# A change to a kernel

A Trainium2 kernel in raw Bass. Each change is traced through the code before it is run; then its result is given, and at the end why.

## The inputs

The reference program's inputs, by name, type and shape:

~~~text
x: float32 [4, 512, 256]
ctx_1024: float32 [4, 1601, 256]
L0_attn_Wq: float32 [256, 256]
L0_attn_Wk: float32 [256, 256]
L0_attn_Wv: float32 [256, 256]
L0_attn_conv_q: float32 [256, 4]
L0_attn_conv_k: float32 [256, 4]
L0_attn_conv_v: float32 [256, 4]
L0_attn_Wb: float32 [256, 4]
L0_attn_fir_s: float32 [256, 3]
L0_attn_fir_m: float32 [256, 15]
L0_attn_fir_l: float32 [256, 64]
L0_attn_gW1: float32 [5376, 512]
L0_attn_gb1: float32 [512]
L0_attn_gW2: float32 [512, 20]
L0_attn_gb2: float32 [20]
L0_attn_log_tau: float32 [4]
L0_attn_eps_logit: float32 [4, 5]
L0_attn_norm_w: float32 [64]
L0_attn_Wo: float32 [256, 256]
L0_xattn_Wk: float32 [256, 256]
L0_xattn_Wv: float32 [256, 256]
L0_xattn_bv: float32 [256]
L0_xattn_Wq: float32 [256, 256]
L0_xattn_bq: float32 [256]
L0_xattn_Wo: float32 [256, 256]
L0_xattn_bo: float32 [256]
L0_ffn_w_gate: int32 [768, 256]
L0_ffn_w_up: int32 [768, 256]
L0_ffn_w_down: int32 [256, 768]
~~~

## The kernel

This version passes the check below. Parts that the changes do not touch are left out, as marked.

~~~python
from contextlib import ExitStack
import concourse.bass as bass
from concourse import mybir
F32 = mybir.dt.float32
I32 = mybir.dt.int32
ALU = mybir.AluOpType
ACT = mybir.ActivationFunctionType
AX = mybir.AxisListType
P = 128
NB, L, D, H = 4, 512, 256, 4
DV = D // H
CT = D // P
TOK = NB * L
TILES = TOK // P
TPB = L // P
C = 32
# ... lines 17 to 19 left out
CONV_K = 4
FIRS = (3, 15, 64)
NF = len(FIRS)
HALO = 64
WIN = HALO + C
NPATH = 5
NKIND = 4
HF = 2 * D
S_CTX = 1601
# ... lines 29 to 32 left out
def sl(buf, p0, n, off, *dims):
    pitch = buf.ap[0][0]
    return bass.AP(buf.tensor, buf.offset + p0 * pitch + off, [[pitch, n]] + [[s, c] for s, c in dims])
def dr(x, off, *dims):
    return bass.AP(x.tensor, off, [[s, c] for s, c in dims])
def phase_one_order():
    steps = [(n, 0, "project", n) for n in range(6 * NB + 1)]
# ... lines 40 to 46 left out
def build(nc, a, out):
    with ExitStack() as ctx:
        WORDS = 53200
        arena = ctx.enter_context(nc.sbuf_tensor("arena", [P, WORDS], F32))
        ps = ctx.enter_context(nc.psum_tensor("ps", [P, 8, 512], F32))
        psv = ps[:, :, :].rearrange("p b n -> p (b n)")
        def sem(name):
            return ctx.enter_context(nc.semaphore(name))
        def at(start, n):
            assert start + n <= WORDS
            return arena[:, start:start + n]
        def bank(i, p0, n, off, *dims):
            return sl(psv, p0, n, 512 * i + off, *dims)
        ident = at(0, 128)
# ... lines 61 to 63 left out
        conv_w = at(388, CT * 3 * CONV_K)
        beta = at(416, TILES * H)
# ... lines 66 to 73 left out
        xT = at(31232, CT * TOK)
        o_tok = xT
        w_in = at(35328, CT * 3 * D)
        w_beta = at(36864, CT * H)
# ... lines 78 to 91 left out
        s_const = sem("s_const")
        s_par = sem("s_par")
        s_x = [sem(f"s_x{b}") for b in range(NB)]
        s_win = sem("s_win")
        zeroed = sem("zeroed")
        beta_mm, beta_ready = sem("beta_mm"), sem("beta_ready")
        projected, tap_first, tap_step, conv_done, silu_done = (
            sem("projected"), sem("tap_first"), sem("tap_step"), sem("conv_done"), sem("silu_done"))
# ... lines 100 to 126 left out
        xT2 = at(27136, CT * TOK)
        st = at(640, C * 40)
        w2_sb = at(1920, 4 * 20)
        b1_col, gb2_row, tau_in, tau_inv = at(2000, 4), at(2004, 10), at(2014, 2), at(2016, 2)
        eps_row, eps_keep, tau_t, nw_col = at(2018, 10), at(2028, 2), at(2030, 4), at(2034, 1)
        sqt = at(2112, C * P)
        hT = at(6656, 4 * TOK)
        statsT = at(14848, TOK)
        w1_s = at(16896, HF)
        w1_x = at(17408, CT * HF)
        lT = at(18432, TOK)
        pr, lg, mx, sm, rs, r64 = at(640, 320), at(960, 320), at(1280, 64), at(1344, 64), at(1408, 64), at(1472, 64)
        mix = sl(fir, 0, P, 2 * C * P, (1, C * P))
# ... lines 140 to 149 stand in the diff
        w_g, w_u, w_d = at(47616, 1536), at(49152, 1536), at(50688, 1536)
        bv_rep = at(52224, CT * P)
# ... lines 152 to 156 left out
        ctx_t = at(13312, 2 * CT * S_CTX)
        pT = at(19716, 13 * L)
        bn6, mv, rstd = at(388, 6), at(400, 32), at(432, 16)
        bqk, bq_col, bo_row = at(448, 2), at(450, 2), at(5120, 256)
# ... lines 161 to 169 stand in the diff
        par_act, par_dve = sem("par_act"), sem("par_dve")
        sq_ready, stat_abs, stat_sq, st_norm, st_ready = (
            sem("sq_ready"), sem("stat_abs"), sem("stat_sq"), sem("st_norm"), sem("st_ready"))
        statsT_zero, st_mm, st_act, st_dve = sem("statsT_zero"), sem("st_mm"), sem("st_act"), sem("st_dve")
        w1s_mm, w1s_ready, hid_mm, hid_act = sem("w1s_mm"), sem("w1s_ready"), sem("hid_mm"), sem("hid_act")
        lT_mm, lT_dve, lg_mm, gate_step, exp_done, pr_ready = (
            sem("lT_mm"), sem("lT_dve"), sem("lg_mm"), sem("gate_step"), sem("exp_done"), sem("pr_ready"))
        mix_pool, mix_dve, mix_sq, mix_sum, mix_sqrt, on_ready = (
            sem("mix_pool"), sem("mix_dve"), sem("mix_sq"), sem("mix_sum"), sem("mix_sqrt"), sem("on_ready"))
        on_mm, on_act, on_dve = sem("on_mm"), sem("on_act"), sem("on_dve")
        x_in = [sem(f"x_in{b}") for b in range(NB)]
        wts_in, wo_in, int_in, int_done = sem("wts_in"), sem("wo_in"), sem("int_in"), sem("int_done")
        wo_scaled, wo_mm, res1, bn, agg, sqrt1, rstd1, x1_ready = (
            sem("wo_scaled"), sem("wo_mm"), sem("res1"), sem("bn"), sem("agg"), sem("sqrt1"), sem("rstd1"), sem("x1_ready"))
# ... lines 184 to 186 left out
        scored, maxed, neg_ready, exped = sem("scored"), sem("maxed"), sem("neg_ready"), sem("exped")
        p_mm, p_kept = [sem(f"p_mm{i}") for i in range(2)], [sem(f"p_kept{i}") for i in range(2)]
        full, free = [sem(f"bank_full{i}") for i in range(2)], [sem(f"bank_free{i}") for i in range(2)]
        inv_ready, res2, sqrt2, rstd2_ready, x2_ready = (
            sem("inv_ready"), sem("res2"), sem("sqrt2"), sem("rstd2_ready"), sem("x2_ready"))
# ... lines 192 to 198 stand in the diff
                if b < NB:
                    steps += [("qk", b, 0), ("qk", b, 1)]
                for r in range(TPB):
                    if b < NB:
                        steps.append(("scores", b, r))
                    if b:
                        steps += {0: [("post", b - 1, i) for i in range(TPB)],
                                  1: [("turn_x2", b - 1, 0), ("turn_x2", b - 1, 1)]
# ... lines 207 to 215 stand in the diff
        MISC = {step: i for i, step in enumerate(x for x in TAIL if x[0] not in ("scores", "turn_p"))}
        def misc(*step):
# ... lines 218 to 220 left out
        NPROJ = 6 * NB
        PROJ_V, PROJ_K, PROJ_Q = 0, 1, 2
        TPS = TILES // SETS
# ... lines 224 to 244 left out
        def fir_dst(n):
            return sl(fir, 0, P, 4 * n, (P, C), (C * P, NF), (1, 4))
        def fir_src(n):
            return bank(6 + n % 2, 0, P, (C - 1) * NF, (-NF, C), (1, NF), (C * NF, 4))
        def stats_dst(n, ct):
            return sl(statsT, DV * ct, 40, 4 * n, (1, 4), (C, BLK))
        def on_dst(n):
            return sl(onT, 0, P, 4 * n, (1, 4), (TOK, CT), (C, BLK))
        def on_src(n):
            return bank(n % 4, 0, P, 0, (P, 4), (DV, CT), (1, DV))
        def p_dst(r, g):
            return sl(pT, 0, P, 4 * g * L + r * P, (L, 4), (1, P))
# ... lines 257 to 269 stand in the diff
                sp.dma_start(sl(tau_in, *half, 0, (1, 2)), dr(a["log_tau"], 2 * ct, (0, DV), (1, 2))).then_inc(s_par, 16)
# ... lines 271 to 286 stand in the diff
                    for h in range(2):
                        sp.dma_start(dr(a["scr_a"], s * P * C * C + (h * QC + q) * C * C,
# ... lines 289 to 293 left out
                sp.dma_start(a_row, dr(a["scr_a"], s * P * C * C, (C * C, P), (1, C * C))).then_inc(a_in, 16)
                sp.wait_ge(solved, s + 1)
                sp.dma_start(dr(a["scr_u"], s * P * C * C, (C * C, P), (1, C * C)), u_row).then_inc(u_out, 16)
# ... lines 297 to 307 left out
            def load_taps(n):
                if n >= 3:
                    sp.wait_ge(fir_mm, n - 2)
                for ct in range(CT):
                    sp.dma_start(sl(taps_ring, 0, WIN, (n % 3) * 768 + ct * 384, (96, 4), (1, 96)),
                                 dr(a["taps"], (ct * P + 4 * n) * NF * (WIN + C - 1),
                                    (NF, WIN), (NF * (WIN + C - 1), 4), (1, C * NF))).then_inc(taps_in[n % 3], 16)
# ... lines 315 to 318 left out
            sp.wait_ge(win_mm, 1)
# ... lines 320 to 335 stand in the diff
            sp.dma_start(bv_col, a["xbv"]).then_inc(wts_in, 16)
            sp.wait_ge(mix_sum, 1)
            sp.dma_start(bo_row, dr(a["xbo"], 0, (0, P), (1, D))).then_inc(wts_in, 16)
            for t in range(0, TILES, TPB):
                sp.dma_start(sl(x1, 0, P, t * D, (D, TPB), (1, D)),
                             dr(a["x"], t * P * D, (D, P), (P * D, TPB), (1, D))).then_inc(x_in[t // TPB], 16)
            def load_ctx(b):
                n = S_CTX // P
# ... lines 344 to 351 left out
                sp.dma_start(sl(ctx_n, 0, P, (b % 2) * 13 * D, (D, n), (1, D)),
                             dr(a["ctx"], b * S_CTX * D, (D, P), (P * D, n), (1, D))).then_inc(ctx_in[b % 2], 16)
# ... lines 354 to 364 left out
            sp.wait_ge(stored, 16 * NB)
        @block.gpsimd
        def _(pool):
            pool.memset(sl(vT, 0, P, -HALO, (1, HALO)), 0.0).then_inc(zeroed, 1)
            pool.memset(bd, 0.0).then_inc(zeroed, 1)
            def normalise(b):
# ... lines 371 to 376 left out
                pool.tensor_tensor(sl(qn, 0, P, 0, (D, TPB), (DV, H), (1, DV)),
                                   sl(raw, 0, P, D, (2 * D, TPB), (DV, H), (1, DV)),
                                   sl(rn, 0, P, H, (8, TPB), (1, H), (0, DV)), ALU.mult).then_inc(qn_done, 1)
# ... lines 380 to 400 left out
            pool.wait_ge(gram_done, TILES)
            pool.wait_ge(silu_done, NPROJ)
            pool.wait_ge(wq_q, 2 * TILES)
# ... lines 404 to 409 left out
            pool.wait_ge(w_turned, TILES)
            pool.wait_ge(solved, SETS)
            pool.wait_ge(u_out, 16 * SETS)
            def load_w1(p):
                pool.dma_start(sl(w1_raw, 0, P, (p % 2) * 8 * HF, (1, 8 * HF)),
                               dr(a["gW1"], (D + p * 1024) * HF, (8 * HF, P), (1, 8 * HF))).then_inc(w1_in[p % 2], 16)
# ... lines 416 to 418 left out
            for p in range(NPATH):
                pool.wait_ge(w1_in[p % 2], 16 * (p // 2 + 1))
                r0 = (p % 2) * 8 * HF
                for n in (4, 2, 1):
# ... lines 423 to 426 left out
                    pool.tensor_tensor(y, x, sl(w1_raw, 0, P, r0 + n * HF, (1, n * HF)), ALU.add).then_inc(w1_add, 1)
# ... lines 428 to 434 left out
            pool.memset(sl(win, 0, HALO, 0, (BLK, CT * P), (BLK // NB, NB)), 0.0).then_inc(win_fixed, 1)
            pool.wait_ge(win_fixed, 1)
            pool.memset(sl(win, 0, C, 1, (BLK, CT * P), (BLK // NB, NB)), 0.0).then_inc(win_fixed, 1)
# ... lines 438 to 443 stand in the diff
                if p:
                    pool.wait_ge(mix_pool, p)
                x = sl(PATHS[p], 0, P, 0, (DV, 2 * C), (1, DV))
                pool.tensor_tensor(x, x, sl(pr, 0, P, p, (NPATH, 2 * C), (0, DV)), ALU.mult).then_inc(mix_pool, 1)
# ... lines 448 to 463 stand in the diff
                if b:
                    pool.wait_ge(x1_bias, b)
                x = sl(x1, 0, P, b * TPB * D, (D, TPB), (1, D))
                pool.tensor_tensor(x, x, sl(b_vo, 0, P, 0, (0, TPB), (1, D)), ALU.add).then_inc(x1_bias, 1)
        @block.scalar
        def _(act):
# ... lines 470 to 477 left out
            def project(n):
                if n < NPROJ:
                    b, j = divmod(n, 6)
                    proj, ct = divmod(j, 2)
# ... lines 482 to 484 left out
                    act.activation(y_of(n), bank(n % 2, 0, P, 0, (1, L)), ACT.Copy,
                                   scale=sl(conv_w, 0, P, ct * 12 + proj * CONV_K + CONV_K - 1, (1, 1))
                                   ).then_inc(tap_first, 1)
                if n:
# ... lines 489 to 494 stand in the diff
                    act.wait_ge(qn_done, b)
                act.activation(sl(raw, 0, P, r * 2 * D, (1, 2 * D)), bank(2, 0, P, 0, (1, 512)), ACT.Copy)
                if t:
                    act.wait_ge(ss_done, t)
                act.activation(sq, bank(2, 0, P, 0, (1, 512)), ACT.Square).then_inc(raw_done, 1)
# ... lines 500 to 504 left out
            def turn_back(t):
# ... lines 506 to 510 left out
                    act.wait_ge(zeroed, 2)
                act.activation(sl(knT, 0, P, (t % 2) * CT * P, (1, CT * P)), bank(4, 0, P, 0, (1, CT * P)), ACT.Copy)
# ... lines 513 to 520 stand in the diff
                elif kind == "turn":
                    turn(n)
# ... lines 523 to 526 left out
            for t in range(TILES + 1):
                if t < TILES and t % 2 == 0:
# ... lines 529 to 531 left out
                if t and t % 2 == 0:
                    act.wait_ge(w_turned, t)
                    act.activation(sl(wq, 0, P, (t - 1) * QC * 2 * C, (NCHUNK * 2 * C, CT), (2 * C, QC), (1, C)),
                                   bank(3, 0, P, 0, (P, CT), (C, QC), (1, C)), ACT.Copy).then_inc(w_act, 1)
            for n in range(STEPS):
                g, q = divmod(n, QC)
                for s in range(SETS):
                    act.wait_ge(o_mm[s], n + 1)
                    act.activation(sl(o_tok, C * q, C, (s * TPS + g) * D, (TPB * D, 2), (1, D)),
                                   bank(2 * s + n % 2, C, C, 0, (D, 2), (1, D)), ACT.Copy).then_inc(o_kept[s], 1)
            for n in range(0, 32, 2):
                act.wait_ge(win_mm, n + 1)
                act.activation(win_dst(n), bank(n % 4, 0, WIN, 0, (1, P), (P, 4)), ACT.Copy).then_inc(win_act, 1)
# ... lines 545 to 564 stand in the diff
            act.wait_ge(par_act, 1)
            act.activation(tau_t[:, 2:4], tau_inv, ACT.Ln, bias=1.0).then_inc(par_act, 1)
            act.activation(eps_row, eps_row, ACT.Sigmoid).then_inc(par_act, 1)
            act.wait_ge(statsT_zero, 1)
# ... lines 569 to 575 stand in the diff
                act.wait_ge(hid_mm, n + 1)
                act.activation(sl(hT, 0, P, m * TOK + b * L, (1, L)), bank(n % 4, 0, P, 0, (1, L)), ACT.Gelu,
# ... lines 578 to 580 left out
            act.wait_ge(mix_dve, 6)
            act.activation(sqt, mix, ACT.Square).then_inc(mix_sq, 1)
            act.wait_ge(mix_sum, 1)
            act.activation(rs, r64, ACT.Sqrt, bias=eps_col[:, 1:2], scale=1.0 / DV).then_inc(mix_sqrt, 1)
            for n in range(0, 8, 2):
                act.wait_ge(on_mm, n + 1)
                act.activation(on_dst(n), on_src(n), ACT.Copy).then_inc(on_act, 1)
# ... lines 588 to 591 left out
            for i, w in enumerate((w_qk, w_vo)):
                act.wait_ge(fold_mm, i + 1)
                act.activation(w, bank(6 + i, 0, P, 0, (1, 512)), ACT.Copy).then_inc(fold_done, 1)
            act.wait_ge(fold_mm, 3)
            act.activation(bqk, bank(4, 0, P, 0, (1, 2)), ACT.Copy).then_inc(fold_done, 1)
            for n in range(8):
                act.wait_ge(x1_mm, n + 1)
                act.activation(sl(x1T, 0, P, n * 256, (P, 2), (TOK, CT), (1, P)),
                               bank(n % 4, 0, P, 0, (256, 2), (P, CT), (1, P)), ACT.Copy).then_inc(x1T_act, 1)
# ... lines 601 to 605 left out
            for kind, b, i in TAIL:
# ... lines 607 to 618 left out
                elif kind == "turn_p":
                    n = TPB * b + i
                    for g in (0, 2):
                        act.wait_ge(p_mm[0], 2 * n + g // 2 + 1)
                        act.activation(p_dst(i, g), bank(4, 0, P, 0, (P, 4), (1, P)), ACT.Copy).then_inc(p_kept[0], 1)
                elif kind == "pv":
                    bk, done = filled(kind, b, i)
                    act.activation(sl(pcT, 0, P, i * L, (1, L)), bank(bk, 0, P, 0, (1, L)), ACT.Copy).then_inc(done, 1)
                elif kind == "turn_x2":
                    bk, done = filled(kind, b, i)
                    act.activation(sl(x2T, 0, P, i * 256, (P, 2), (L, CT), (1, P)),
                                   bank(bk, 0, P, 0, (256, 2), (P, CT), (1, P)), ACT.Copy).then_inc(done, 1)
# ... lines 631 to 637 left out
                if kind in ("post", "down") and i == TPB - 1:
                    k = 2 * b + (kind == "down")
                    act.wait_ge(agg, TILES + TPB * (k + 1))
                    act.activation(rstd2, sl(mv2, 0, P, 1, (2, TPB)), ACT.Sqrt, bias=eps_col[:, 1:2]).then_inc(sqrt2, 1)
        @block.tensor
        def _(pe):
            def betas():
                for b in range(NB):
                    pe.wait_ge(s_x[b], 16)
                for t in range(TILES):
                    for ct in range(CT):
                        last = pe.matmul(bank(7, 0, P, t * H, (1, H)), sl(xT, 0, P, ct * TOK + t * P, (1, P)),
                                         sl(w_beta, 0, P, ct * H, (1, H)), start=(ct == 0), stop=(ct == CT - 1))
                last.then_inc(beta_mm, 1)
            def project(n):
                if n >= NPROJ:
                    return
                b, j = divmod(n, 6)
                proj, ct = divmod(j, 2)
                if n >= 2:
                    pe.wait_ge(conv_done, n - 1)
                for k in range(CT):
                    last = pe.matmul(bank(n % 2, 0, P, 0, (1, L)),
                                     sl(w_in, 0, P, k * 3 * D + proj * D + ct * P, (1, P)),
                                     sl(xT, 0, P, k * TOK + b * L, (1, L)), start=(k == 0), stop=(k == CT - 1))
# ... lines 663 to 668 stand in the diff
                for kq in range(2):
                    for ct in range(CT):
                        last = pe.transpose(bank(2, 0, P, kq * D + ct * P, (1, P)),
                                            sl(qkT, 0, P, ((b % 2) * 2 + kq) * CT * L + ct * L + r * P, (1, P)), ident)
# ... lines 673 to 679 left out
            def turn_back(t):
# ... lines 681 to 686 left out
                for ct in range(CT):
# ... lines 688 to 690 left out
                    last = pe.transpose(bank(5, 0, P, ct * 256 + P, (1, P)),
                                        sl(qn, 0, P, r * D + ct * P, (1, P)), ident)
                last.then_inc(back_turned, 1)
            def gram(t):
# ... lines 695 to 697 left out
                    pe.wait_ge(gram_masked, QC * t)
                for ct in range(CT):
# ... lines 700 to 708 stand in the diff
                elif kind == "turn":
                    turn(n)
                elif kind == "turn_back":
                    if n == 0:
                        pe.wait_ge(beta_ready, 1)
# ... lines 714 to 716 left out
            def make_uw(t):
                s = t // TPS
                pe.wait_ge(u_in[s], 16 * QC)
                if t == 0:
                    pe.wait_ge(conv_done, NPROJ)
                    pe.wait_ge(raw_done, TILES)
                    pe.wait_ge(vb_done, TILES)
# ... lines 724 to 742 left out
            def scan_in(n, s):
                g, q = divmod(n, QC)
                if n == 0:
                    pe.wait_ge(w_act, TILES // 2)
                    pe.wait_ge(w_dve, TILES // 2)
                    pe.wait_ge(uw_act, TILES // 2)
                    pe.wait_ge(uw_dve, TILES // 2)
                    pe.wait_ge(wq_q, 2 * TILES)
                    pe.wait_ge(state_zero, 1)
                    pe.wait_ge(gram_masked, QC * TILES)
# ... lines 753 to 802 left out
            for n in range(24):
# ... lines 804 to 809 left out
                if k == 2:
                    pe.wait_ge(blk_act, 8)
                    pe.wait_ge(blk_dve, 8)
                for w in range(4):
# ... lines 814 to 817 left out
                    last = pe.transpose(bank(n % 4, 0, P, w * P, (1, P)), src, ident)
                last.then_inc(blk_mm, 1)
            pe.wait_ge(win_fixed, 2)
# ... lines 821 to 827 stand in the diff
                                         sl(win, 0, WIN, (ct * P + 4 * n + c) * BLK, (1, BLK)),
                                         sl(taps_ring, 0, WIN, (n % 3) * 768 + ct * 384 + c * 96, (1, 96)),
                                         start=True, stop=True, skip_group_check=True)
                last.then_inc(fir_mm, 1)
            pe.wait_ge(w1_add, 3 * NPATH)
            pe.wait_ge(gate_in, 48)
            for p in range(NPATH):
# ... lines 835 to 858 stand in the diff
                pe.wait_ge(hid_act, 4 * (b + 1))
                if b >= 2:
                    pe.wait_ge(lT_dve, b - 1)
                for m in range(4):
                    last = pe.matmul(bank(6 + b % 2, 0, 20, 0, (1, L)), sl(w2_sb, 0, P, m * 20, (1, 20)),
                                     sl(hT, 0, P, m * TOK + b * L, (1, L)), start=(m == 0), stop=(m == 3))
                last.then_inc(lT_mm, 1)
            pe.wait_ge(lT_dve, NB)
# ... lines 867 to 879 left out
            pe.wait_ge(wo_scaled, 1)
# ... lines 881 to 905 left out
            pe.wait_ge(res1, TILES)
# ... lines 907 to 922 left out
            for kind, b, i in TAIL:
# ... lines 924 to 931 left out
                elif kind == "scores":
# ... lines 933 to 941 left out
                    for c in range(4):
                        w = min(512, S_CTX - 512 * c)
                        for k in range(CT):
# ... lines 945 to 951 stand in the diff
                    for g in range(4):
# ... lines 953 to 985 left out
                elif kind in ("gate", "up"):
# ... lines 987 to 989 left out
                    pe.wait_ge(int_done, 3)
# ... lines 991 to 1002 left out
        def _(dve):
# ... lines 1004 to 1091 left out
            dve.wait_ge(s_const, 16 * 7)
            for t in range(TILES + 1):
                if t < TILES and t % 2 == 1:
                    dve.wait_ge(uw_mm, t + 1)
                    dve.tensor_copy(sl(vk, 0, P, t * 512, (D, 2), (DV, H), (1, DV)), bank(1, 0, P, 0, (DV, 2), (P, H), (1, DV))).then_inc(uw_dve, 1)
# ... lines 1097 to 1100 left out
            for n in range(STEPS):
# ... lines 1102 to 1110 left out
                for s in range(SETS):
                    dve.wait_ge(s_mm[s], n + 1)
                    dve.tensor_tensor(sl(state, 0, P, s * 512, (P, 4), (1, P)), bank(4 + s, 0, P, 0, (P, 4), (1, P)),
                                      sl(mask_heads, 0, P, 0, (0, 4), (1, P)), ALU.mult).then_inc(state_ready[s], 1)
            for n in range(1, 32, 2):
                dve.wait_ge(win_mm, n + 1)
                dve.tensor_copy(win_dst(n), bank(n % 4, 0, WIN, 0, (1, P), (P, 4))).then_inc(win_dve, 1)
# ... lines 1118 to 1143 stand in the diff
            dve.tensor_scalar(tau_t[:, 0:2], tau_in, -1.0, None, ALU.mult).then_inc(par_dve, 1)
            dve.wait_ge(par_dve, 1)
            dve.tensor_tensor(tau_t[:, 0:2], tau_t[:, 0:2], tau_in, ALU.max).then_inc(par_dve, 1)
            dve.wait_ge(par_act, 2)
            dve.tensor_scalar(tau_in, tau_in, 0.0, 0.5, ALU.max, ALU.add).then_inc(par_dve, 1)
            dve.wait_ge(par_dve, 3)
            dve.tensor_tensor(tau_in, tau_in, tau_t[:, 2:4], ALU.add).then_inc(par_dve, 1)
# ... lines 1151 to 1153 left out
            dve.tensor_copy(w1_s, bank(4, 0, P, 0, (1, HF))).then_inc(w1s_ready, 1)
            dve.wait_ge(statsT_zero, 1)
# ... lines 1156 to 1162 stand in the diff
            dve.wait_ge(par_dve, 6)
            dve.tensor_reduce(eps_keep, sl(eps_row, 0, P, 0, (NPATH, 2), (1, NPATH)), AX.X, ALU.add).then_inc(par_dve, 1)
            dve.wait_ge(par_dve, 7)
            dve.tensor_scalar(eps_keep, eps_keep, -1.0, 1.0, ALU.mult, ALU.add).then_inc(par_dve, 1)
            for b in range(NB):
# ... lines 1168 to 1170 left out
            dve.tensor_tensor(sl(lg, 0, P, 0, (10, C), (1, 10)), bank(5, 0, P, 0, (10, C), (1, 10)),
                              sl(gb2_row, 0, P, 0, (0, C), (1, 10)), ALU.add).then_inc(gate_step, 1)
# ... lines 1173 to 1175 left out
            dve.tensor_tensor(lg3, lg3, sl(tau_inv, 0, P, 0, (0, C), (1, 2), (0, NPATH)), ALU.mult).then_inc(gate_step, 1)
            dve.wait_ge(gate_step, 2)
            lg2 = sl(lg, 0, P, 0, (NPATH, 2 * C), (1, NPATH))
            dve.tensor_reduce(mx, lg2, AX.X, ALU.max).then_inc(mix_step, 1)
            dve.wait_ge(mix_step, 1)
            dve.tensor_tensor(lg2, lg2, sl(mx, 0, P, 0, (1, 2 * C), (0, NPATH)), ALU.subtract).then_inc(gate_step, 1)
            dve.wait_ge(exp_done, 1)
            pr2 = sl(pr, 0, P, 0, (NPATH, 2 * C), (1, NPATH))
            dve.tensor_reduce(sm, pr2, AX.X, ALU.add).then_inc(mix_step, 1)
# ... lines 1185 to 1187 left out
            dve.tensor_tensor(sl(rs, 0, P, 0, (2, C), (1, 2)), sl(rs, 0, P, 0, (2, C), (1, 2)),
                              sl(eps_keep, 0, P, 0, (0, C), (1, 2)), ALU.mult).then_inc(mix_step, 1)
            dve.wait_ge(mix_step, 4)
            dve.tensor_tensor(pr2, pr2, sl(rs, 0, P, 0, (1, 2 * C), (0, NPATH)), ALU.mult).then_inc(mix_step, 1)
            dve.wait_ge(mix_step, 5)
            dve.tensor_tensor(sl(pr, 0, P, 0, (10, C), (1, 10)), sl(pr, 0, P, 0, (10, C), (1, 10)),
                              sl(eps_row, 0, P, 0, (0, C), (1, 10)), ALU.add).then_inc(pr_ready, 1)
            dve.wait_ge(pr_ready, 1)
            for p in range(2, NPATH):
                x = sl(PATHS[p], 0, P, 0, (DV, 2 * C), (1, DV))
                dve.tensor_tensor(x, x, sl(pr, 0, P, p, (NPATH, 2 * C), (0, DV)), ALU.mult).then_inc(mix_dve, 1)
            for i, x in enumerate((o_blk, v_blk, PATHS[0])):
                dve.wait_ge(mix_dve, 3 + i)
                if i == 2:
                    dve.wait_ge(mix_pool, 3)
                dve.tensor_tensor(mix, mix, x, ALU.add).then_inc(mix_dve, 1)
            dve.wait_ge(mix_sq, 1)
            dve.tensor_reduce(r64, sl(sqt, 0, P, 0, (DV, 2 * C), (1, DV)), AX.X, ALU.add).then_inc(mix_sum, 1)
# ... lines 1206 to 1209 left out
            dve.tensor_tensor(x, x, sl(r64, 0, P, 0, (1, 2 * C), (0, DV)), ALU.mult).then_inc(on_ready, 1)
# ... lines 1211 to 1216 left out
            for t in range(TILES):
# ... lines 1218 to 1220 left out
                dve.tensor_tensor(x, x, bank(t % 4, 0, P, 0, (1, D)), ALU.add).then_inc(res1, 1)
# ... lines 1222 to 1238 left out
            dve.tensor_tensor(b_vo, bank(5, 0, P, 0, (1, D)), bo_row, ALU.add).then_inc(bvo_ready, 1)
# ... lines 1240 to 1243 left out
            def statistics(k, i, x):
                n = TPB * k + i
                dve.wait_ge(res2, n + 1)
                dve.wait_ge(agg, TILES + n)
# ... lines 1248 to 1250 left out
                dve.wait_ge(bn, TILES + n + 1)
                dve.bn_aggr(mv2[:, 2 * i:2 * i + 2], bn6).then_inc(agg, 1)
            def centre(k, src, dst, done):
# ... lines 1254 to 1256 left out
                for i in range(TPB):
                    dve.tensor_scalar(sl(dst, 0, P, i * D, (1, D)), sl(src, 0, P, i * D, (1, D)),
                                      mv2[:, 2 * i:2 * i + 1], rstd2[:, i:i + 1], ALU.subtract, ALU.mult
                                      ).then_inc(done, 1)
# ... lines 1261 to 1270 stand in the diff
                    for g in (1, 3):
                        dve.wait_ge(p_mm[1], 2 * n + g // 2 + 1)
# ... lines 1273 to 1277 left out
                elif kind == "post":
# ... lines 1279 to 1285 left out
                    dve.scalar_tensor_tensor(out=x, in0=bank(bk, 0, P, 0, (1, D)),
                                             scalar=sl(sm_inv, 0, P, n % 8, (1, 1)), in1=x,
                                             op0=ALU.mult, op1=ALU.add).then_inc(res2, 1)
# ... lines 1289 to 1300 left out
                elif kind == "down":
                    bk, done = filled(kind, b, i)
                    x = sl(x2, 0, P, i * D, (1, D))
                    dve.tensor_tensor(x, x, bank(bk, 0, P, 0, (1, D)), ALU.add).then_inc(res2, 1)
# ... lines 1305 to 1358 left out
~~~

## The check

Each version is built for the chip and then run in the instruction-level simulator with its race detector on. The run must end, and the outputs must be finite and agree with the reference within bounds. A version can fail by a data race, a semaphore race, a deadlock, NaN or inf, wrong values, a read of memory that it has not written, or a refusal by the build. The simulator fills memory that was never written with NaN and refuses most reads of bytes that still belong to an earlier tile.

## Change 1, to the kernel above

~~~diff
--- before.py
+++ after.py
@@ -140,10 +140,11 @@
         onT = xT2
         x1 = at(31232, TILES * D)
         x1T = at(27136, CT * TOK)
-        w_o, x_q, x_k, x_v, x_oT = (at(35328 + 512 * i, 512) for i in range(5))
+        w_o = at(20480, 512)
+        x_q, x_k, x_v, x_oT = (at(35840 + 512 * i, 512) for i in range(4))
         w_qk, w_vo, b_vo = at(37888, 512), at(38400, 512), at(38912, 256)
         p_sb = at(39168, 2 * 1664)
-        stage_i = at(39168, 1536)
+        stage_i = at(20992, 1536)
         x2 = at(42496, TPB * D)
         hF = at(43520, FT * L)
         x2T = at(46592, CT * L)
@@ -161,9 +162,10 @@
         sm_max, sm_neg, sm_sum, sm_inv = at(456, 8), at(464, 8), at(472, 8), at(480, 8)
         mv2, rstd2 = at(488, 8), at(496, 4)
         bv_col = at(500, 2)
+        sm_part = at(502, 4)
         win_mm, win_act, win_dve, win_fixed = sem("win_mm"), sem("win_act"), sem("win_dve"), sem("win_fixed")
         blk_mm, blk_act, blk_dve = sem("blk_mm"), sem("blk_act"), sem("blk_dve")
-        fir_mm, fir_act, fir_dve = sem("fir_mm"), sem("fir_act"), sem("fir_dve")
+        fir_mm, fir_act = sem("fir_mm"), sem("fir_act")
         taps_in = [sem(f"taps_in{i}") for i in range(3)]
         w1_in = [sem(f"w1_in{i}") for i in range(2)]
         w1_add, w1x_in, xT2_in, gate_in = sem("w1_add"), sem("w1x_in"), sem("xT2_in"), sem("gate_in")
@@ -192,7 +194,10 @@
         mix_step, bv_ready = sem("mix_step"), sem("bv_ready")
         silu_g, h_ready, y_ready, stored = sem("silu_g"), sem("h_ready"), sem("y_ready"), sem("stored")
         PATHS = [sl(fir, 0, P, i * C * P, (1, C * P)) for i in range(NF)] + [o_blk, v_blk]
-        STAT_ORDER = (4, 3, 0, 1, 2)
+        STATS = [(4, 0), (4, 1), (3, 0), (3, 1)] + [(p, h) for h in range(2) for p in range(NF)]
+        def fir_between(j):
+            ends = (0, 2, 6, 10, 16, 20, 24, 32)
+            return (ends[j - 1], ends[j]) if 0 < j < 8 else (0, 0)
         def tail_order():
             steps = []
             for b in range(NB + 1):
@@ -207,9 +212,10 @@
                                      + [(k, b - 1, m) for m in range(3) for k in ("gate", "up")],
                                   2: [(k, b - 1, m) for m in range(3, FT) for k in ("gate", "up")],
                                   3: [("down", b - 1, i) for i in range(TPB)]}[r]
-                    if b < NB:
-                        steps.append(("turn_p", b, r))
+                    if b < NB and r:
+                        steps.append(("turn_p", b, r - 1))
                 if b < NB:
+                    steps.append(("turn_p", b, TPB - 1))
                     steps += [("pv", b, 0), ("pv", b, 1)]
             return steps
         TAIL = tail_order()
@@ -257,13 +263,23 @@
         block = ctx.enter_context(nc.Block())
         @block.sync
         def _(sp):
+            sp.dma_start(sl(xT, 0, P, 0, (TOK, CT), (1, L)),
+                         dr(a["xT"], 0, (TOK, P), (P * TOK, CT), (1, L))).then_inc(s_x[0], 16)
+            for i, w in enumerate((a["Wv"], a["Wk"], a["Wq"])):
+                sp.dma_start(sl(w_in, 0, P, i * D, (3 * D, CT), (1, D)),
+                             w.rearrange("(c p) n -> p c n", p=P)).then_inc(s_win, 16)
+            sp.dma_start(sl(w_beta, 0, P, 0, (H, CT), (1, H)),
+                         a["Wb"].rearrange("(c p) n -> p c n", p=P)).then_inc(s_win, 16)
+            for i, w in enumerate((a["conv_v"], a["conv_k"], a["conv_q"])):
+                sp.dma_start(sl(conv_w, 0, P, i * CONV_K, (3 * CONV_K, CT), (1, CONV_K)),
+                             w.rearrange("(c p) k -> p c k", p=P)).then_inc(s_const, 16)
             sp.dma_start(ident, a["ident"]).then_inc(s_const, 16)
             sp.dma_start(mask_gram, a["mask_gram"]).then_inc(s_const, 16)
             sp.dma_start(mask_heads, a["mask_heads"]).then_inc(s_const, 16)
             sp.dma_start(eps_col, a["eps"]).then_inc(s_const, 16)
-            for i, w in enumerate((a["conv_v"], a["conv_k"], a["conv_q"])):
-                sp.dma_start(sl(conv_w, 0, P, i * CONV_K, (3 * CONV_K, CT), (1, CONV_K)),
-                             w.rearrange("(c p) k -> p c k", p=P)).then_inc(s_const, 16)
+            for b in range(1, NB):
+                sp.dma_start(sl(xT, 0, P, b * L, (TOK, CT), (1, L)),
+                             dr(a["xT"], b * L, (TOK, P), (P * TOK, CT), (1, L))).then_inc(s_x[b], 16)
             for ct in range(CT):
                 half = (DV * ct, DV)
                 sp.dma_start(sl(gb2_row, *half, 0, (1, 10)), dr(a["gb2"], 10 * ct, (0, DV), (1, 10))).then_inc(s_par, 16)
@@ -271,16 +287,6 @@
                 sp.dma_start(sl(eps_row, *half, 0, (1, 10)), dr(a["eps_logit"], 10 * ct, (0, DV), (1, 10))
                              ).then_inc(s_par, 16)
                 sp.dma_start(sl(nw_col, *half, 0, (1, 1)), a["norm_w"].rearrange("(a b) -> a b", b=1)).then_inc(s_par, 16)
-            sp.dma_start(sl(xT, 0, P, 0, (TOK, CT), (1, L)),
-                         dr(a["xT"], 0, (TOK, P), (P * TOK, CT), (1, L))).then_inc(s_x[0], 16)
-            for i, w in enumerate((a["Wv"], a["Wk"], a["Wq"])):
-                sp.dma_start(sl(w_in, 0, P, i * D, (3 * D, CT), (1, D)),
-                             w.rearrange("(c p) n -> p c n", p=P)).then_inc(s_win, 16)
-            sp.dma_start(sl(w_beta, 0, P, 0, (H, CT), (1, H)),
-                         a["Wb"].rearrange("(c p) n -> p c n", p=P)).then_inc(s_win, 16)
-            for b in range(1, NB):
-                sp.dma_start(sl(xT, 0, P, b * L, (TOK, CT), (1, L)),
-                             dr(a["xT"], b * L, (TOK, P), (P * TOK, CT), (1, L))).then_inc(s_x[b], 16)
             for s in range(SETS):
                 sp.wait_ge(gram_masked, QC * TPS * (s + 1))
                 for q in range(QC):
@@ -320,16 +326,15 @@
             sp.dma_start(sl(xT2, 0, P, 0, (TOK, CT), (1, TOK)), a["xT"].rearrange("(c p) n -> p c n", p=P)).then_inc(xT2_in, 16)
             sp.wait_ge(fir_mm, 32)
             sp.dma_start(sl(w1_x, 0, P, 0, (HF, CT), (1, HF)), a["gW1"][0:D, :].rearrange("(c p) n -> p c n", p=P)).then_inc(w1x_in, 16)
+            sp.dma_start(sl(w_o, 0, P, 0, (D, CT), (1, D)), a["Wo"].rearrange("(c p) n -> p c n", p=P)).then_inc(wo_in, 16)
             sp.wait_ge(w1s_mm, 1)
             for i, (name, w) in enumerate((("wgT", w_g), ("wuT", w_u), ("wdT", w_d))):
                 if i:
                     sp.wait_ge(int_done, i)
-                else:
-                    sp.wait_ge(mix_dve, 6)
                 n = a[name].shape[1]
                 sp.dma_start(sl(stage_i, 0, P, 0, (n, 1536 // n), (1, n)).bitcast(I32),
                              a[name].rearrange("(c p) n -> p c n", p=P)).then_inc(int_in, 16)
-            sp.dma_start(sl(w_o, 0, P, 0, (D, CT), (1, D)), a["Wo"].rearrange("(c p) n -> p c n", p=P)).then_inc(wo_in, 16)
+            sp.wait_ge(mix_dve, 6)
             for w, name in ((x_q, "xWq"), (x_k, "xWk"), (x_v, "xWv"), (x_oT, "xWoT")):
                 sp.dma_start(sl(w, 0, P, 0, (D, CT), (1, D)), a[name].rearrange("(c p) n -> p c n", p=P)).then_inc(wts_in, 16)
             sp.dma_start(bq_col, a["xbq"]).then_inc(wts_in, 16)
@@ -438,6 +443,17 @@
             pool.wait_ge(win_fixed, 2)
             pool.wait_ge(fir_mm, 32)
             pool.memset(statsT, 0.0).then_inc(statsT_zero, 1)
+            pool.wait_ge(statsT_zero, 1)
+            pool.wait_ge(wo_in, 16)
+            pool.wait_ge(s_par, 16 * 8)
+            pool.tensor_scalar(w_o, w_o, nw_col, None, ALU.mult).then_inc(wo_scaled, 1)
+            pool.wait_ge(wo_scaled, 1)
+            for i, w in enumerate((w_g, w_u, w_d)):
+                pool.wait_ge(int_in, 16 * (i + 1))
+                if i:
+                    pool.wait_ge(int_done, i)
+                pool.tensor_scalar(w, stage_i.bitcast(I32), 1.0 / 127.0, None, ALU.mult).then_inc(int_done, 1)
+            pool.wait_ge(int_done, 3)
             pool.wait_ge(pr_ready, 1)
             pool.wait_ge(statsT_zero, 1)
             for p in range(2):
@@ -448,16 +464,6 @@
             pool.wait_ge(mix_pool, 2)
             pool.tensor_tensor(PATHS[0], PATHS[0], PATHS[1], ALU.add).then_inc(mix_pool, 1)
             pool.wait_ge(mix_pool, 3)
-            for i, w in enumerate((w_g, w_u, w_d)):
-                pool.wait_ge(int_in, 16 * (i + 1))
-                if i:
-                    pool.wait_ge(int_done, i)
-                pool.tensor_scalar(w, stage_i.bitcast(I32), 1.0 / 127.0, None, ALU.mult).then_inc(int_done, 1)
-            pool.wait_ge(int_done, 3)
-            pool.wait_ge(wo_in, 16)
-            pool.wait_ge(s_par, 16 * 8)
-            pool.tensor_scalar(w_o, w_o, nw_col, None, ALU.mult).then_inc(wo_scaled, 1)
-            pool.wait_ge(wo_scaled, 1)
             pool.wait_ge(bvo_ready, 1)
             for b in range(NB):
                 pool.wait_ge(x1_mm, 2 * (b + 1))
@@ -489,6 +495,9 @@
                     silu(n - 1)
             def turn(t):
                 b, r = divmod(t, TPB)
+                if t == 0:
+                    act.wait_ge(beta_mm, 1)
+                    act.activation(beta, bank(7, 0, P, 0, (1, TILES * H)), ACT.Sigmoid).then_inc(beta_ready, 1)
                 act.wait_ge(kq_turned, t + 1)
                 if b and r == 0:
                     act.wait_ge(kn_done, b)
@@ -513,8 +522,6 @@
                 act.activation(sl(bd, 0, DV, (t % 2) * CT * 512, (256, 2 * CT), (1, P)),
                                bank(5, 0, DV, 0, (P, 2 * CT), (1, P)), ACT.Copy).then_inc(back_act, 1)
             act.wait_ge(s_const, 16 * 7)
-            act.wait_ge(beta_mm, 1)
-            act.activation(beta, bank(7, 0, P, 0, (1, TILES * H)), ACT.Sigmoid).then_inc(beta_ready, 1)
             for kind, n in ORDER:
                 if kind == "project":
                     project(n)
@@ -545,20 +552,21 @@
             for n in range(0, 24, 2):
                 act.wait_ge(blk_mm, n + 1)
                 act.activation(blk_dst(n), blk_src(n), ACT.Copy).then_inc(blk_act, 1)
-            for n in range(0, 32, 2):
-                act.wait_ge(fir_mm, n + 1)
-                act.activation(fir_dst(n), fir_src(n), ACT.Copy).then_inc(fir_act, 1)
-            for i, p in enumerate(STAT_ORDER):
-                if i == 2:
-                    act.wait_ge(fir_dve, 16)
-                    act.wait_ge(fir_act, 16)
-                if i == 0:
-                    act.wait_ge(blk_act, 12)
-                    act.wait_ge(blk_dve, 12)
+            act.wait_ge(blk_act, 12)
+            act.wait_ge(blk_dve, 12)
+            for j, (p, h) in enumerate(STATS):
+                if j < 2:
+                    pass
                 else:
-                    act.wait_ge(stat_sq, i)
-                act.activation(sqt, PATHS[p], ACT.Square).then_inc(sq_ready, 1)
-            act.wait_ge(stat_sq, NPATH)
+                    act.wait_ge(stat_sq, j - 1)
+                for n in range(*fir_between(j)):
+                    act.wait_ge(fir_mm, n + 1)
+                    act.activation(fir_dst(n), fir_src(n), ACT.Copy).then_inc(fir_act, 1)
+                if p < NF:
+                    act.wait_ge(fir_act, 16 * (h + 1))
+                act.activation(sl(sqt, 0, P, (j % 2) * C * DV, (DV, C), (1, DV)), sl(PATHS[p], 0, P, h * DV, (P, C), (1, DV)),
+                               ACT.Square).then_inc(sq_ready, 1)
+            act.wait_ge(stat_sq, 2 * NPATH)
             act.activation(sl(st, 0, P, 3, (4, 320)), sl(st, 0, P, 1, (4, 320)), ACT.Sqrt).then_inc(st_norm, 1)
             act.wait_ge(par_dve, 2)
             act.activation(tau_inv, tau_t[:, 0:2], ACT.Exp, scale=-1.0).then_inc(par_act, 1)
@@ -569,7 +577,7 @@
             for n in range(0, 8, 2):
                 act.wait_ge(st_mm, n + 1)
                 for ct in range(CT):
-                    last = act.activation(stats_dst(n, ct), bank(n % 4, 0, 40, ct * DV, (P, 4), (1, DV)), ACT.Copy)
+                    last = act.activation(stats_dst(n, ct), bank(4 + n % 4, 0, 40, ct * DV, (P, 4), (1, DV)), ACT.Copy)
                 last.then_inc(st_act, 1)
             for n in range(16):
                 b, m = divmod(n, 4)
@@ -663,6 +671,9 @@
                 last.then_inc(projected, 1)
             def turn(t):
                 b, r = divmod(t, TPB)
+                if t == 0:
+                    betas()
+                    pe.wait_ge(s_const, 16 * 7)
                 pe.wait_ge(silu_done, 6 * (b + 1))
                 if t:
                     pe.wait_ge(raw_done, t)
@@ -700,9 +711,7 @@
                     last = pe.matmul(bank(6 + ct, 0, P, 0, (1, 512)), sl(knT, 0, P, ((t % 2) * CT + ct) * P, (1, P)),
                                      sl(bd, 0, P, ((t % 2) * CT + ct) * 512, (1, 512)), start=True, stop=True)
                 last.then_inc(gram_done, 1)
-            pe.wait_ge(s_const, 16 * 7)
             pe.wait_ge(s_win, 16 * 4)
-            betas()
             for kind, n in ORDER:
                 if kind == "project":
                     project(n)
@@ -821,7 +830,7 @@
             for n in range(32):
                 pe.wait_ge(taps_in[n % 3], 32 * (n // 3 + 1))
                 if n >= 2:
-                    pe.wait_ge((fir_act, fir_dve)[n % 2], n // 2)
+                    pe.wait_ge(fir_act, n - 1)
                 for c in range(4):
                     for ct in range(CT):
                         last = pe.matmul(bank(6 + n % 2, DV * ct, DV, c * 96, (1, 96)),
@@ -835,24 +844,30 @@
                 last = pe.matmul(bank(4, 0, P, 0, (1, HF)), sl(expand, 0, P, p * P, (1, P)),
                                  sl(w1_part, 0, P, p * HF, (1, HF)), start=(p == 0), stop=(p == NPATH - 1))
             last.then_inc(w1s_mm, 1)
+            def hidden_x(n):
+                b, m = divmod(n, 4)
+                for k in range(CT):
+                    pe.matmul(bank(n % 4, 0, P, 0, (1, L)), sl(w1_x, 0, P, k * HF + m * P, (1, P)),
+                              sl(xT2, 0, P, k * TOK + b * L, (1, L)), start=(k == 0), stop=False)
+            pe.wait_ge(w1x_in, 16)
+            pe.wait_ge(xT2_in, 16)
+            for n in range(4):
+                hidden_x(n)
             pe.wait_ge(st_ready, 1)
+            pe.wait_ge(w1s_ready, 1)
+            pe.wait_ge(fir_act, 32)
             for n in range(8):
                 ring(n, 0, st_act, st_dve)
                 for w in range(4):
-                    last = pe.transpose(bank(n % 4, 0, 40, w * P, (1, P)), sl(st, 0, P, (4 * n + w) * 40, (1, 40)), ident)
+                    last = pe.transpose(bank(4 + n % 4, 0, 40, w * P, (1, P)), sl(st, 0, P, (4 * n + w) * 40, (1, 40)), ident)
                 last.then_inc(st_mm, 1)
             pe.wait_ge(st_act, 4)
             pe.wait_ge(st_dve, 4)
-            pe.wait_ge(w1s_ready, 1)
-            pe.wait_ge(w1x_in, 16)
-            pe.wait_ge(xT2_in, 16)
             for n in range(16):
                 b, m = divmod(n, 4)
                 if n >= 4:
                     pe.wait_ge(hid_act, n - 3)
-                for k in range(CT):
-                    pe.matmul(bank(n % 4, 0, P, 0, (1, L)), sl(w1_x, 0, P, k * HF + m * P, (1, P)),
-                              sl(xT2, 0, P, k * TOK + b * L, (1, L)), start=(k == 0), stop=False)
+                    hidden_x(n)
                 pe.matmul(bank(n % 4, 0, P, 0, (1, L)), sl(w1_s, 0, P, m * P, (1, P)),
                           sl(statsT, 0, P, b * L, (1, L)), start=False, stop=True).then_inc(hid_mm, 1)
             for b in range(NB):
@@ -945,7 +960,7 @@
                             last = pe.matmul(bank(c, 0, P, 0, (1, w)), sl(qk_sb, 0, P, k * L + i * P, (1, P)),
                                              sl(ctx_t, 0, P, ((b % 2) * CT + k) * S_CTX + 512 * c, (1, w)),
                                              start=(k == 0), stop=(k == CT - 1))
-                    last.then_inc(scored, 1)
+                        last.then_inc(scored, 1)
                 elif kind == "turn_p":
                     n = TPB * b + i
                     pe.wait_ge(exped, n + 1)
@@ -1118,26 +1133,22 @@
             for n in range(1, 24, 2):
                 dve.wait_ge(blk_mm, n + 1)
                 dve.tensor_copy(blk_dst(n), blk_src(n)).then_inc(blk_dve, 1)
-            for n in range(1, 32, 2):
-                dve.wait_ge(fir_mm, n + 1)
-                dve.tensor_copy(fir_dst(n), fir_src(n)).then_inc(fir_dve, 1)
-            for i, p in enumerate(STAT_ORDER):
-                if i == 0:
-                    dve.wait_ge(blk_act, 12)
-                    dve.wait_ge(blk_dve, 12)
-                if i == 2:
-                    dve.wait_ge(fir_act, 16)
-                    dve.wait_ge(fir_dve, 16)
-                x = sl(PATHS[p], 0, P, 0, (DV, 2 * C), (1, DV))
-                dve.tensor_reduce(sl(st, 0, P, p * 8, (40, C), (4, 2)), x, AX.X, ALU.add)
-                dve.tensor_reduce(sl(st, 0, P, p * 8 + 2, (40, C), (4, 2)), x, AX.X, ALU.add,
+            dve.wait_ge(blk_act, 12)
+            dve.wait_ge(blk_dve, 12)
+            for j, (p, h) in enumerate(STATS):
+                if p < NF:
+                    dve.wait_ge(fir_act, 16 * (h + 1))
+                x = sl(PATHS[p], 0, P, h * DV, (P, C), (1, DV))
+                to = p * 8 + h * 4
+                dve.tensor_reduce(sl(st, 0, P, to, (40, C)), x, AX.X, ALU.add)
+                dve.tensor_reduce(sl(st, 0, P, to + 2, (40, C)), x, AX.X, ALU.add,
                                   apply_absolute_value=True).then_inc(stat_abs, 1)
-                dve.wait_ge(sq_ready, i + 1)
-                dve.tensor_reduce(sl(st, 0, P, p * 8 + 1, (40, C), (4, 2)), sl(sqt, 0, P, 0, (DV, 2 * C), (1, DV)),
+                dve.wait_ge(sq_ready, j + 1)
+                dve.tensor_reduce(sl(st, 0, P, to + 1, (40, C)), sl(sqt, 0, P, (j % 2) * C * DV, (DV, C), (1, DV)),
                                   AX.X, ALU.add).then_inc(stat_sq, 1)
             dve.wait_ge(st_norm, 1)
-            dve.wait_ge(stat_sq, NPATH)
-            dve.wait_ge(stat_abs, NPATH)
+            dve.wait_ge(stat_sq, 2 * NPATH)
+            dve.wait_ge(stat_abs, 2 * NPATH)
             dve.tensor_scalar(sl(st, 0, P, 0, (4, 320), (1, 3)), sl(st, 0, P, 0, (4, 320), (1, 3)), 1.0 / DV, None,
                               ALU.mult).then_inc(st_ready, 1)
             dve.wait_ge(s_par, 16 * 8)
@@ -1156,7 +1167,7 @@
             for n in range(1, 8, 2):
                 dve.wait_ge(st_mm, n + 1)
                 for ct in range(CT):
-                    last = dve.tensor_copy(stats_dst(n, ct), bank(n % 4, 0, 40, ct * DV, (P, 4), (1, DV)))
+                    last = dve.tensor_copy(stats_dst(n, ct), bank(4 + n % 4, 0, 40, ct * DV, (P, 4), (1, DV)))
                 last.then_inc(st_dve, 1)
             dve.wait_ge(par_act, 3)
             dve.tensor_scalar(eps_row, eps_row, 0.2, None, ALU.mult).then_inc(par_dve, 1)
@@ -1261,10 +1272,14 @@
             for kind, b, i in TAIL:
                 n = TPB * b + i
                 if kind == "scores":
-                    dve.wait_ge(scored, n + 1)
-                    dve.tensor_reduce(sl(sm_max, 0, P, n % 8, (1, 1)), bank(0, 0, P, 0, (1, S_CTX)), AX.X, ALU.max
-                                      ).then_inc(maxed, 1)
-                    dve.wait_ge(maxed, n + 1)
+                    for c in range(4):
+                        dve.wait_ge(scored, 4 * n + c + 1)
+                        last = dve.tensor_reduce(sl(sm_part, 0, P, c, (1, 1)), bank(c, 0, P, 0, (1, min(512, S_CTX - 512 * c))),
+                                                 AX.X, ALU.max)
+                    last.then_inc(maxed, 1)
+                    dve.wait_ge(maxed, 2 * n + 1)
+                    dve.tensor_reduce(sl(sm_max, 0, P, n % 8, (1, 1)), sm_part, AX.X, ALU.max).then_inc(maxed, 1)
+                    dve.wait_ge(maxed, 2 * n + 2)
                     dve.tensor_scalar(sl(sm_neg, 0, P, n % 8, (1, 1)), sl(sm_max, 0, P, n % 8, (1, 1)), -1.0 / 16.0,
                                       None, ALU.mult).then_inc(neg_ready, 1)
                 elif kind == "turn_p":
~~~

### Trace

1. The hunks in order.
- Layout: `w_o` moves to 20480..20992, `stage_i` to 20992..22528, and `x_q` to `x_oT` keep 35840 onwards.
- `sm_part` is added at 502..506 and `fir_dve` goes.
- `STATS` (10 half-path entries) and `fir_between` replace `STAT_ORDER`.
- TAIL: `turn_p` comes one step later.
- SP start: xT batch 0, the weights and the conv taps come first, then the constants, then xT batches 1 to 3, then parameters.
- SP later: the `w_o` load follows `fir_mm` 32, and the int loads no longer wait for `mix_dve` 6.
- Pool: `w_o` scaling and int conversion come before the mix.
- ACT: the beta sigmoid moves into `turn(0)`, all FIR copies are on ACT between squares, and stats come out of banks 4 to 7.
- PE: `betas()` and the `s_const` wait move into `turn(0)`, FIR waits on `fir_act`, `hidden_x` is hoisted, stat transposes use banks 4 to 7, and `scored` increments per bank.
- DVE: stats run by halves, and scores use four partial maxima.

2. Layout. `lT` is 18432..20480, so `w_o` starts at its end, and `stage_i` starts at the end of `w_o`. `pT` is 19716..26372 and covers both, but it is written in TAIL. The int loads now wait for `fir_mm` 32 and `w1s_mm` 1. The places of `win`, `fir`, `o_blk` and `w1_part` are left out, so whether 20480..22528 and `w_g` are free at those points cannot be settled here. `sm_part` at 502 starts where the two-word `bv_col` (500) ends.

3. FIR counts. PE at n waits `fir_act` n-1. Trip 2 waits 1 (copy 0 out of bank 6), trip 16 waits 15, and trip 31 waits 30 (copy 29 out of bank 7). `fir_between` yields 0-2, 2-6, 6-10, 10-16, 16-20, 20-24 and 24-32 for j = 1..7, so all 32 copies are made once. `fir_dst(n)` writes channels 4n..4n+3. Half 0 is therefore n < 16, wanted at j = 4, where `fir_act` is 16. Half 1 is wanted at j = 7, where it is 32. This closes by `act.wait_ge(fir_act, 16 * (h + 1))`.

4. Squares. Square j uses words (j % 2) * 2048 of `sqt` and waits `stat_sq` j-1, which is the reduce of j-2. j = 2 waits 1 and j = 9 waits 8. DVE waits `sq_ready` j+1. Can the two cycle? DVE at j = 4 wants `fir_act` 16, while ACT at j = 4 wants only `stat_sq` 3, already reached. There is no cycle. `to = p * 8 + h * 4` matches the old (40, C), (4, 2) pattern.

Squares 0 and 1 no longer follow any `fir_mm` wait, so `sqt` and `st` are written earlier. What lives there then is in left-out lines.

5. Scores. `scored` rises four per row, and DVE waits 4n+1 to 4n+4. `maxed` rises by two per row: 2n+1 for the partials, 2n+2 for the maximum. The partial reduces without increments precede the incrementing one on DVE. Readers of `maxed` outside the printed lines are not visible. The widths are 512, 512, 512 and 65, which sum to 1601.

6. Hoisted hidden matmuls. For n = 0..3 they open groups in banks 0 to 3 with `start=(k == 0)`, and `stop` comes later. The stat transposes now write banks 4 to 7. Bank 4 was `w1_s`'s source, covered by `pe.wait_ge(w1s_ready, 1)`. Banks 6 and 7 are covered by `fir_act` 32. Trips n >= 4 run `hidden_x` after the `hid_act` wait. Banks 0 to 3 were last drained by the blk copies. FIR trips wait for `fir_act`, and ACT reaches its first FIR copy only after `blk_act` 12 and `blk_dve` 12, so PE trip 2 and everything after it is behind those drains. That closes.

7. Pool order. `wo_scaled` now needs `wo_in` 16, issued after `fir_mm` 32, and the int loads need `w1s_mm` 1. SP's int loads wait for `int_done` i, which Pool supplies before it asks for `pr_ready`. There is no cycle. The operands are SBUF only, so Pool may take them.

8. Move of `betas()`. Who waits for the arrival of xT? The old PE prologue was:
`pe.wait_ge(s_const, 16 * 7)`, `pe.wait_ge(s_win, 16 * 4)`, `betas()`,
and `betas()` opens with `for b in range(NB): pe.wait_ge(s_x[b], 16)`. So every projection stood behind all four xT loads. The new prologue is `pe.wait_ge(s_win, 16 * 4)` and then the ORDER loop.

`project(n)` is printed whole: the return test, the two divmods, `if n >= 2: pe.wait_ge(conv_done, n - 1)`, and then the matmuls whose moving operand is `sl(xT, 0, P, k * TOK + b * L, (1, L))`. It has no `s_x` wait. Is one hidden? The printed lines run without a gap from `def betas()` to the matmul, and the hunk after them begins at `last.then_inc(projected, 1)`.

9. Can `turn(0)` come first and give the waits? It calls `betas()` before its own wait `pe.wait_ge(silu_done, 6 * (b + 1))`, but the ACT queue drains projections 0 to 5 in ORDER as well. If PE ran `turn(0)` first, ACT's `turn(0)`, placed by the same ORDER, would wait `kq_turned` 1. That needs `silu_done` 6 from later ACT steps, and the run would hang. So on any ORDER that runs, projections 0 to 5 precede `turn(0)`, and they read xT batch 0 with no wait on `s_x[0]`.

10. Could another edge supply the order? The xT batch 0 DMA is issued first on SP, and the four `s_win` DMAs follow. The Trainium skill's DMA page says completion is not FIFO per issuing engine, that two DMAs through the same engine are not ordered, and that only the full increment of its completion semaphore means that all of a DMA's data has landed. `s_win` at 64 therefore says nothing sound about `s_x[0]`. `conv_done` does not help trips 0 and 1 either: they do not wait for it.

11. Trip by trip: project(0) is b = 0, proj = 0, ct = 0. It reads words 31232..31744 and 33280..33792 (k = 0, 1) on all partitions, exactly the destination of the first SP load. The write is a DMA, the read is a PE matmul, and only `s_win` lies between them. This is an unordered write and read of SBUF. If the load were late, the matmul would read never-written bytes, which the simulator fills with NaN. The load was issued before four others, so its data may well be there in time, yet the missing edge remains on every schedule.

12. The beta side of the move: the ACT sigmoid in `turn(0)` waits `beta_mm` 1, signalled by PE before its transposes. Bank 7 is next written by `gram`, which follows `turn_back(0)` and its wait `beta_ready` 1. That part holds.

13. Weighing. The counts in FIR, squares, scores and the hoisted groups agree. Unseen placements leave some doubt about the earlier writes to `sqt` and `w_g`, but those come much later. The first fault met is certain: project(0) reads xT with no `s_x[0]` wait. The race detector should report a data race on xT between the SP load and the first PE matmul. A NaN read would need the load to land late, and is less likely to be named first.

Verdict before the run: it fails with a data race (chance of passing: 4 in 100).

### Result

The version failed with a data race.

~~~text
RaceCondition: Single-core race (core 0)
READ(arena) without proper synchronization with prior op WRITE(arena) that updates s_x1 to 16, but this READ only waited on s_x1 >= 0. The prior op is SDMA packets on HWDGE queue of SP (qSPDynamicHW) engines 0,1,2,3,4,5,6,7,8,9,10,11,12,13,14,15 (#12 on engine 0).
Prior Instruction I-64 :  SP DMACopy out=[dt.float32@arena_set+31744:[[53200, 128], [2048, 2], [1, 512]]] in=[dt.float32@in_xT_dram_set+512:[[2048, 128], [262144, 2], [1, 512]]] queue=qSPDynamicHW mode=Copy oob_is_err=True cce_op=AluOpType.bypass single_packet=False ant_dge_precooked=True  update:S[s_x1]+=16
Current Instruction I-1453 :  PE Matmult wait:S[conv_done]>=5 out=[dt.float32@ps_set:[[4096, 128], [1, 512]]] in=[dt.float32@arena_set+31744:[[53200, 128], [1, 512]], dt.float32@arena_set+35328:[[53200, 128], [1, 128]]] start_tensor_calc=True stop_tensor_calc=False tile_size=(128, 128) tile_position=(0, 0) 
~~~

## Trying a fix

Step 8 found this missing wait, but the message names batch 1. I-1453, waiting `conv_done` 5, is project(6); it reads 31744, written by I-64, without `s_x1`. `betas()` moved too late to guard it. Each batch's first PE projection needs `s_x[b]`, batch 0 included.

~~~diff
--- before.py
+++ after.py
@@ -665,4 +665,6 @@
                 if n >= 2:
                     pe.wait_ge(conv_done, n - 1)
+                if j == 0:
+                    pe.wait_ge(s_x[b], 16)
                 for k in range(CT):
                     last = pe.matmul(bank(n % 2, 0, P, 0, (1, L)),
~~~

At n = 0, 6, 12 and 18, PE now waits for all 16 increments of that batch's own load, and its queue carries the order to the other five projections. The SP loads ask for nothing from PE, so no cycle arises, and `betas()` can repeat the waits safely. The remaining risk is a hidden later fault: the earlier writes to `sqt`, `stage_i` and `w_g` rest on placements left out. Passing is likely. Chance of passing: 82 in 100.

The patched version passed the check.

The run confirms that the added waits close the reported race, and no later fault showed in the simulator; the patched version was not run on a chip. It cures the fault and keeps all of the change. "batch 0 included" is false as a need: `s_win` at 64 already covers that earlier 16-engine load, so its wait is only spare order. The claim that every batch's first projection needs its wait goes beyond the message, which shows the need for batch 1 only. The lines that build ORDER are left out, so `betas()` in `turn(0)` may already stand ahead of the first projections of batches 2 and 3. No run tested each batch's wait alone.

## Why change 1 failed

Before the change, `betas()` ran ahead of PE's ORDER loop, so its waits on all four `s_x` semaphores protected every later read of `xT`. The rule is from the message and from the Trainium skill's DMA page: a load's data is sure at its own full semaphore count, and the count of loads issued before it does not cover it. A chip could read stale or partly landed `xT` too, though no run on one is shown.

The trace in hindsight. The forecast of a data race was right. Step 8 decided it, by finding the `s_x` waits gone with `betas()`.

Step 13 is false: "The first fault met is certain: project(0)". The reported read is project(6), from batch 1. Step 11's "This is an unordered write and read of SBUF" and "the missing edge remains on every schedule" fail likewise for batch 0. Step 10's "says nothing sound about `s_x[0]`" is too strong: these 128-partition loads use all 16 engines, and the DMA page says each engine's increment lands after that engine's earlier writes. The trace never tested batches 1 to 3, whose loads follow the `s_win` loads.

Step 4's "Squares 0 and 1 no longer follow any `fir_mm` wait" is false for square 1: `fir_between(1)` is (0, 2), so ACT waits `fir_mm` 1 and 2 before it, and only square 0 follows none. Step 2 and the end of step 4 rested on left-out lines. The patched version's pass settles those placements, and the counts of steps 3 to 7, for the simulator.

To carry over. When a call that contains DMA waits is moved later, list every reader that stood behind those waits. Check each load separately, above all those issued after the loads that are still waited for.
